# A change to a kernel

A Trainium2 kernel in Tile for eight cores. Each change is traced through the code before it is run; then its result is given, and at the end why.

## The inputs

From the reference program:

~~~python
kernel_name = 'mk_cond_resid_d4_seqx_r2_b9a6c9'
~~~

The reference program's inputs, by name, type and shape, before any split over the cores:

~~~text
x: bfloat16 [128, 128, 2048]
cond_128: bfloat16 [128, 128]
fside_S_0: bfloat16 [128]
L0_cond_weight: bfloat16 [128, 32, 9]
L0_cond_c_weight: bfloat16 [128, 128]
L1_cond_W0: bfloat16 [128, 128]
L1_cond_b0: bfloat16 [128]
L1_cond_W1: bfloat16 [128, 128]
L1_cond_b1: bfloat16 [128]
L1_cond_W2: bfloat16 [128, 8]
L1_cond_b2: bfloat16 [8]
L1_cond_weight: bfloat16 [8, 128, 128, 1]
L1_cond_bias_k: bfloat16 [8, 128]
L2_cond_W0: bfloat16 [128, 128]
L2_cond_b0: bfloat16 [128]
L2_cond_W1: bfloat16 [128, 128]
L2_cond_b1: bfloat16 [128]
L2_cond_W2: bfloat16 [128, 8]
L2_cond_b2: bfloat16 [8]
L2_cond_weight: bfloat16 [8, 128, 128, 1]
L2_cond_bias_k: bfloat16 [8, 128]
L3_cond_weight: bfloat16 [128, 32, 9]
L3_cond_c_weight: bfloat16 [128, 128]
~~~

## The kernel

This version passes the check below.

~~~python
from contextlib import ExitStack
from concourse import bass, mybir
from concourse.libnrt import ArmIdentity, get_dma_mask_from_physical
from concourse.masks import make_identity
NB = 18
NSLOT = 4
NRING = 9
NARMS = 128
L = 2048
H = L // 4
BF = mybir.dt.bfloat16
F32 = mybir.dt.float32
ACTF = mybir.ActivationFunctionType
ALU = mybir.AluOpType
AX = mybir.AxisListType
ET = mybir.EngineType
def input_shard_spec():
    return {}
def _routes():
    arms = [ArmIdentity(k, n=NARMS) for k in range(NARMS)]
    return {a.logical: a for a in arms}
def kernel(tc, ins, outs):
    nc = tc.nc
    out = outs[0]
    x = ins["x"]
    with ExitStack() as es:
        pool = es.enter_context(tc.tile_pool(name="keep", bufs=1))
        pbig = es.enter_context(tc.tile_pool(name="pbig", bufs=6, space=bass.MemoryType.PSUM))
        psml = es.enter_context(tc.tile_pool(name="psml", bufs=2, space=bass.MemoryType.PSUM))
        def ps_small(shape, dt, name):
            return psml.tile(shape, dt, name=name, tag="psml")
        def pbig_tile(name, shape=(128, H), dt=F32):
            return pbig.tile(list(shape), dt, name=name, tag="pbig")
        def sb(name, shape, dt=BF, tag=None):
            return pool.tile(shape, dt, name=name, tag=tag or name)
        def pair(name, shape, dt=BF):
            return [sb(f"{name}{i}", shape, dt) for i in range(2)]
        rbuf = sb("rbuf", [128, NSLOT, 7, L])
        o_ring = [sb(f"o{i}", [128, L]) for i in range(NRING)]
        xn = pair("xn", [128, L])
        X_t = pair("X", [128, 4, 514])
        P_t = pair("P", [128, 4, 514])
        y_t = pair("y", [128, 4, H])
        acc_t = pair("acc", [128, 128], F32)
        acc_odd = sb("acc_odd", [128, 128], F32)
        m0_t = pair("m0", [128, 128])
        m1_t = pair("m1", [128, 128])
        MT_t = pair("MT", [128, 128])
        bm_t = pair("bm", [128, 4], F32)
        ident = sb("ident", [128, 128])
        cond = sb("cond", [128, 128])
        W0 = pair("W0", [128, 128])
        W1 = pair("W1", [128, 128])
        W2 = sb("W2", [128, 2, 8])
        brow = sb("brow", [1, 5, 128])
        b2row = sb("b2row", [1, 2, 8])
        bk = sb("bk", [16, 2, 128])
        wn = pair("wn", [128, 32, 9])
        wp = pair("wp", [128, 16, 32])
        cw = pair("cw", [128, 128])
        wk = pair("wk", [128, 8, 128])
        w2T = sb("w2T", [128, 8, 128])
        Wt = pair("Wt", [128, 12, 128])
        onesb = sb("onesb", [16, 128])
        warm = sb("warm", [1, 8], F32)
        S = sb("S", [128, 4, 32])
        G = sb("G", [128, 4], F32)
        condT = sb("condT", [128, NB])
        bias = sb("bias", [128, 2, NB], F32)
        ex = sb("ex", [128, 2, 2, 8], F32)
        att = sb("att", [128, 2, NB, 8], F32)
        rs = sb("rs", [128, 2, 2], F32)
        bkT = sb("bkT", [128, 2, 8], F32)
        NR = NB - 2
        bv = sb("bv", [128, 2, 2], F32)
        b1v = sb("b1v", [128, NB])
        b2rep = sb("b2rep", [128, 4, NB], F32)
        dg = o_ring[NRING - 1][:].rearrange("p (i k c) -> p i k c", i=2, k=8)
        zeros = o_ring[0]
        ident_sq = ident[:, 0:128]
        def x_at(r):
            return o_ring[r + 3] if r in (2, 3) else xn[r % 2]
        def load_x(r, p, lo=0, hi=L):
            b = p * 2 + r if r < 2 else p * 16 + (r - 2)
            nc.sync.dma_start(
                out=x_at(r)[:, lo:hi], in_=x[bass.ds(b, 1), :, lo:hi].rearrange("o c l -> (o c) l")
            )
        def slot(r):
            return r if r < NRING else 2 + (r - NRING) % (NRING - 2)
        def load_wk(i):
            nc.sync.dma_start(
                out=wk[i][:],
                in_=ins[f"L{i + 1}_cond_weight"][:, :, :, :].rearrange("k o i u -> o k (i u)"),
            )
        phys = _routes()
        mid, edge, head = H // 2, H // 2 + 16, H // 2 + 32
        es.enter_context(tc.manual_schedule())
        nc.vector.memset(zeros[:, 0:128], 0.0)
        nc.vector.memset(bk[:], 0.0)
        nc.scalar.dma_start(out=cond[:], in_=ins["cond_128"][:, :])
        nc.scalar.activation(warm[:], zeros[0:1, 0:8], ACTF.Gelu)
        nc.sync.dma_start(out=wn[0][:], in_=ins["L0_cond_weight"][:, :, :])
        for i in (0, 1):
            nc.scalar.dma_start(out=W0[i][:], in_=ins[f"L{i + 1}_cond_W0"][:, :])
        for i in (0, 1):
            nc.gpsimd.dma_start(out=brow[:, i, :], in_=ins[f"L{i + 1}_cond_b0"][:].unsqueeze(0))
        make_identity(nc, ident_sq)
        for i in (0, 1):
            nc.gpsimd.dma_start(out=brow[:, 2 + i, :], in_=ins[f"L{i + 1}_cond_b1"][:].unsqueeze(0))
        for i in (0, 1):
            nc.gpsimd.dma_start(out=b2row[:, i, :], in_=ins[f"L{i + 1}_cond_b2"][:].unsqueeze(0))
        nc.gpsimd.dma_start(out=brow[:, 4, :], in_=ins["fside_S_0"][:].unsqueeze(0))
        for i in (0, 1):
            nc.gpsimd.dma_start(out=bk[8 * i : 8 * i + 8, i, :], in_=ins[f"L{i + 1}_cond_bias_k"][:, :])
        pid = nc.partition_id()
        load_x(0, pid, 0, 4 * head)
        for i in (0, 1):
            nc.sync.dma_start(out=W1[i][:], in_=ins[f"L{i + 1}_cond_W1"][:, :])
        for i in (0, 1):
            nc.sync.dma_start(out=W2[:, i, :], in_=ins[f"L{i + 1}_cond_W2"][:, :])
        for i, ln in ((0, "L0"), (1, "L3")):
            nc.sync.dma_start(out=cw[i][:], in_=ins[f"{ln}_cond_c_weight"][:, :])
        load_x(0, pid, 4 * head, L)
        load_wk(0)
        nc.sync.dma_start(out=wn[1][:], in_=ins["L3_cond_weight"][:, :, :])
        load_wk(1)
        load_x(1, pid)
        load_x(2, pid)
        load_x(3, pid)
        nc.vector.memset(onesb[:], 1.0)
        for w in wp:
            nc.vector.memset(w[:, 0:3, :], 0.0)
            nc.vector.memset(w[:, 12:16, :], 0.0)
        for P in X_t + P_t:
            nc.vector.memset(P[:, :, 0:1], 0.0)
            nc.vector.memset(P[:, :, 513:514], 0.0)
        nc.vector.memset(G[:], 0.0)
        for g in range(4):
            nc.vector.memset(G[32 * g : 32 * g + 32, g : g + 1], 1.0)
        def warm_pe(n):
            pz = pbig_tile("pz", (128, 128))
            for _ in range(n):
                nc.tensor.matmul(pz[:], lhsT=zeros[:, 0:128], rhs=zeros[:, 0:128], start=True, stop=True)
        def evac(eng, o, i, b=None):
            if eng == "A":
                if b is None:
                    nc.scalar.copy(o, i)
                else:
                    nc.scalar.activation(o, i, ACTF.Identity, bias=b)
            elif b is None:
                nc.vector.tensor_copy(o, i)
            else:
                nc.vector.tensor_scalar(o, i, b, None, op0=ALU.add)
        def wp_fill(i, eng):
            eng.tensor_copy(wp[i][:, 3:12, :], wn[i][:].rearrange("p c t -> p t c"))
            eng.tensor_tensor(wp[i][:, 7, :], wp[i][:, 7, :], S[:, 0, :], op=ALU.add)
        def conv_weights(i, engs, groups=(0, 4, 8)):
            for a in groups:
                pw = pbig_tile("pw", (128, 4, 128), BF)
                for b in range(4):
                    nc.tensor.transpose(
                        pw[:, b, :],
                        wp[i][:, a + b : a + b + 4, :].rearrange("p t c -> p (t c)"),
                        ident_sq,
                    )
                evac(engs[a // 4], Wt[i][:, a : a + 4, :], pw[:])
        cwT = sb("cwT", [128, 2, 128], tag="wn0")
        def conv_bias_in():
            pc = ps_small([128, 2, 128], BF, "pc")
            for i in (0, 1):
                nc.tensor.transpose(pc[:, i, :], cw[i][:], ident_sq)
            nc.vector.tensor_copy(cwT[:], pc[:])
        def conv_bias():
            pb = ps_small([128, 2, NB], F32, "pb")
            for i in (0, 1):
                nc.tensor.matmul(pb[:, i, :], lhsT=cwT[:, i, :], rhs=condT[:], start=True, stop=False)
                nc.tensor.matmul(
                    pb[:, i, :], lhsT=brow[:, 4, :], rhs=onesb[0:1, 0:NB], start=False, stop=True
                )
            return pb
        def mlp(W, rhs, rows, h):
            ph = ps_small([128, 2, NB], F32, "ph")
            for i in (0, 1):
                nc.tensor.matmul(ph[:, i, :], lhsT=W[i][:], rhs=rhs(i), start=True, stop=False)
                nc.tensor.matmul(
                    ph[:, i, :], lhsT=brow[:, rows + i, :], rhs=onesb[0:1, 0:NB], start=False, stop=True
                )
            nc.scalar.activation(h[:], ph[:], ACTF.Gelu)
        def softmax_first(lg):
            v = lg[:, 0:32].rearrange("p (i r k) -> p i r k", i=2, r=2)
            mx = sb("mx", [128, 2, 2], F32)
            d = sb("d", [128, 2, 2, 8], F32)
            bb = sb("bb", [128, 2, 8], F32)
            nc.vector.tensor_copy(bb[:], lg[:, 32:48].rearrange("p (i k) -> p i k", i=2))
            nc.vector.tensor_tensor(
                d[:], v, bb[:].unsqueeze(2).broadcast_to([128, 2, 2, 8]), op=ALU.add
            )
            nc.vector.tensor_reduce(mx[:], d[:], axis=AX.X, op=ALU.max)
            nc.vector.tensor_tensor(
                d[:], d[:], mx[:].unsqueeze(3).broadcast_to([128, 2, 2, 8]), op=ALU.subtract
            )
            nc.scalar.activation(ex[:, :, 0:2, :], d[:], ACTF.Exp)
        def normalise_first(between):
            sm = sb("sm", [128, 2, 2], F32, tag="mx")
            nc.vector.tensor_reduce(sm[:], ex[:, :, 0:2, :], axis=AX.X, op=ALU.add)
            between[0]()
            nc.vector.reciprocal(rs[:], sm[:])
            between[1]()
            nc.vector.tensor_tensor(
                att[:, :, 0:2, :],
                ex[:, :, 0:2, :],
                rs[:].unsqueeze(3).broadcast_to([128, 2, 2, 8]),
                op=ALU.mult,
            )
        def mix_bias_first(one, two):
            pr = sb("pr", [128, 2, 2, 8], F32, tag="d")
            nc.vector.tensor_tensor(
                pr[:],
                att[:, :, 0:2, :],
                bkT[:].unsqueeze(2).broadcast_to([128, 2, 2, 8]),
                op=ALU.mult,
            )
            one()
            nc.vector.tensor_reduce(bv[:, :, 0:2], pr[:], axis=AX.X, op=ALU.add)
            two()
            return mix_bias_rows(bv[:], 0, 2)
        def mix_bias_rows(src, r0, n):
            nc.vector.tensor_copy(b1v[:, r0 : r0 + n], src[:, 0, :])
            gb = sb(f"gb{r0}", [128, 4, n])
            nc.vector.tensor_tensor(
                gb[:],
                G[:].unsqueeze(2).broadcast_to([128, 4, n]),
                src[:, 1, :].unsqueeze(1).broadcast_to([128, 4, n]),
                op=ALU.mult,
            )
            return gb
        def mix_bias_mm(gb, r0, n):
            p4 = ps_small([128, 4, n], F32, "p4")
            nc.tensor.matmul(p4[:], lhsT=S[:].rearrange("p a b -> p (a b)"), rhs=gb[:], start=True, stop=True)
            nc.vector.tensor_copy(b2rep[:, :, r0 : r0 + n], p4[:])
        def logits_rest(lg):
            for i in (0, 1):
                o = lg[0:NR, 8 * i : 8 * i + 8]
                nc.tensor.matmul(o, lhsT=h2[:, i, 2:NB], rhs=W2[:, i, :], start=True, stop=False)
                nc.tensor.matmul(o, lhsT=onesb[0:1, 0:NR], rhs=b2row[:, i, :], start=False, stop=True)
        aT = sb("aT", [NR, 2, 8])
        def softmax_rest(lg):
            v = lg[0:NR, 0:16].rearrange("p (i k) -> p i k", i=2)
            mx = sb("mxr", [NR, 2], F32)
            d = sb("dr", [NR, 2, 8], F32)
            nc.vector.tensor_reduce(mx[:], v, axis=AX.X, op=ALU.max)
            nc.vector.tensor_tensor(d[:], v, mx[:].unsqueeze(2).broadcast_to([NR, 2, 8]), op=ALU.subtract)
            nc.scalar.activation(d[:], d[:], ACTF.Exp)
            return d
        def normalise_rest(d, between=()):
            def step(n):
                if n < len(between):
                    between[n]()
            sm = sb("smr", [NR, 2], F32, tag="mxr")
            nc.vector.tensor_reduce(sm[:], d[:], axis=AX.X, op=ALU.add)
            step(0)
            rc = sb("rcr", [NR, 2], F32)
            nc.vector.reciprocal(rc[:], sm[:])
            step(1)
            nc.vector.tensor_tensor(aT[:], d[:], rc[:].unsqueeze(2).broadcast_to([NR, 2, 8]), op=ALU.mult)
            step(2)
            big = sb("big", [NR, 2, NR, 8])
            nc.vector.tensor_tensor(
                big[:],
                aT[:].unsqueeze(2).broadcast_to([NR, 2, NR, 8]),
                ident[0:NR, 0:NR].unsqueeze(1).unsqueeze(3).broadcast_to([NR, 2, NR, 8]),
                op=ALU.mult,
            )
            return big
        def spread_rest(big):
            prep = ps_small([128, 2, NR, 8], F32, "prep")
            nc.tensor.matmul(prep[:], lhsT=onesb[0:NR, :], rhs=big[:], start=True, stop=True)
            nc.vector.tensor_copy(att[:, :, 2:NB, :], prep[:])
        atT = sb("atT", [16, NR])
        def spread_bias():
            pat = ps_small([16, NR], BF, "pat")
            nc.tensor.transpose(pat[:], aT[:].rearrange("p i k -> p (i k)"), ident[0:NR, 0:NR])
            nc.vector.tensor_copy(atT[:], pat[:])
        def mix_bias_rest(atT):
            pbv = ps_small([128, 2, NR], F32, "pbv")
            for i in (0, 1):
                nc.tensor.matmul(pbv[:, i, :], lhsT=bk[:, i, :], rhs=atT[:], start=True, stop=True)
            return mix_bias_rows(pbv[:], 2, NR)
        def mats_bias_mm(r, o):
            for g in range(4):
                for j in range(4):
                    nc.tensor.matmul(
                        o[32 * j : 32 * j + 32, g : g + 1],
                        lhsT=m1_t[r % 2][:, 32 * g : 32 * g + 32],
                        rhs=b1v[:, r : r + 1],
                        start=True,
                        stop=True,
                    )
        def mats_mm(r, between=None):
            m0, m1, MT, bm = m0_t[r % 2], m1_t[r % 2], MT_t[r % 2], bm_t[r % 2]
            pm = ps_small([128, 132], F32, "pm")
            nc.tensor.matmul(pm[:, 0:128], lhsT=m0[:, 0:128], rhs=m1[:], start=True, stop=True)
            if between is None:
                mats_bias_mm(r, pm[:, 128:132])
                nc.scalar.copy(MT[:], pm[:, 0:128])
                nc.vector.tensor_tensor(bm[:], pm[:, 128:132], b2rep[:, :, r], op=ALU.add)
            else:
                nc.scalar.copy(MT[:], pm[:, 0:128])
                between()
                pmb = pbig_tile("pmb", (128, 4))
                mats_bias_mm(r, pmb[:])
                nc.vector.tensor_tensor(bm[:], pmb[:], b2rep[:, :, r], op=ALU.add)
        def stt_ops(r):
            ops = []
            for k in range(8):
                for i, w in ((0, wk[0]), (1, w2T)):
                    m = (m0_t, m1_t)[i][r % 2][:, 0:128]
                    acc = acc_t[i]
                    def op(i=i, k=k, w=w, m=m, acc=acc):
                        nc.vector.scalar_tensor_tensor(
                            m if k == 7 else acc[:],
                            w[:, k, :],
                            att[:, i, r, k : k + 1],
                            ident_sq if k == 0 else acc[:],
                            op0=ALU.mult,
                            op1=ALU.add,
                        )
                    ops.append(op)
            return ops
        queue = []
        def pop(n):
            for _ in range(min(n, len(queue))):
                queue.pop(0)()
        def poly_g(r, g, eng, lo=0, hi=H):
            ps = pbig_tile("psx")
            xv = x_at(r)[:].rearrange("p (m j) -> p j m", j=4)
            for j in range(4):
                nc.tensor.matmul(
                    ps[32 * j : 32 * j + 32, 0 : hi - lo],
                    lhsT=ident[:, 32 * g : 32 * g + 32],
                    rhs=xv[:, j, lo:hi],
                    start=True,
                    stop=True,
                )
            evac(eng, X_t[r % 2][:, g, 1 + lo : 1 + hi], ps[:, 0 : hi - lo])
        def conv_jp(i, r, jp, eng, lo=0, hi=H, between=None):
            src = (X_t, P_t)[i][r % 2]
            if i == 0:
                dst = y_t[r % 2][:, jp, lo:hi]
            else:
                dst = o_ring[slot(r)][:].rearrange("p (m j) -> p m j", j=4)[:, lo:hi, jp]
            ps = pbig_tile("psc")
            for s in range(3):
                for g in range(4):
                    nc.tensor.matmul(
                        ps[32 * g : 32 * g + 32, 0 : hi - lo],
                        lhsT=Wt[i][:, 4 * s - jp + 3, 32 * g : 32 * g + 32],
                        rhs=src[:, g, s + lo : s + hi],
                        start=s == 0,
                        stop=s == 2,
                    )
            if between is not None:
                between()
            evac(eng, dst, ps[:, 0 : hi - lo], bias[:, i, r : r + 1])
        def mix_g(r, g, eng, lo=0, hi=H):
            y, MT, bm = y_t[r % 2], MT_t[r % 2], bm_t[r % 2]
            ps = pbig_tile("psm")
            for j in range(4):
                nc.tensor.matmul(
                    ps[32 * j : 32 * j + 32, 0 : hi - lo],
                    lhsT=MT[:, 32 * g : 32 * g + 32],
                    rhs=y[:, j, lo:hi],
                    start=True,
                    stop=True,
                )
            evac(eng, P_t[r % 2][:, g, 1 + lo : 1 + hi], ps[:, 0 : hi - lo], bm[:, g : g + 1])
        def body(r, hi):
            def conv_in(jps):
                if r + 1 < hi:
                    for jp in jps:
                        conv_jp(0, r + 1, jp, "ADAA"[jp])
            for g in range(4):
                mix_g(r, g, "ADAA"[g])
                if g == 1:
                    pop(5)
            conv_in((0, 1))
            pop(3)
            for jp in range(4):
                conv_jp(1, r, jp, "ADAA"[jp])
                if jp == 1:
                    pop(5)
            conv_in((2,))
            pop(16)
            conv_in((3,))
            if r + 1 < hi:
                mats_mm(r + 1)
            if r + 2 < hi:
                for g in range(4):
                    poly_g(r + 2, g, "ADAA"[g])
                if r + 4 < hi:
                    load_x(r + 4, pid)
                queue.extend(stt_ops(r + 2))
        def body_half(r):
            for g in range(4):
                mix_g(r, g, "ADAD"[g])
            pop(3)
            conv_jp(0, r + 1, 0, "A")
            for lo in (0, mid):
                for jp in range(4):
                    conv_jp(1, r, jp, "AADA"[jp], lo, lo + mid)
                    if jp == 1:
                        pop(4)
            pop(16)
            for jp in range(1, 4):
                conv_jp(0, r + 1, jp, "ADAA"[jp])
            mats_mm(r + 1)
            for g in range(4):
                poly_g(r + 2, g, "ADAA"[g])
            load_x(r + 4, pid)
            queue.extend(stt_ops(r + 2))
        warm_pe(13)
        for g in range(4):
            q = slice(32 * g, 32 * g + 32)
            nc.vector.tensor_copy(S[q, :, :], ident[q, q].unsqueeze(1).broadcast_to([32, 4, 32]))
        wp_fill(0, nc.vector)
        pt = ps_small([128, 128], BF, "pt")
        nc.tensor.transpose(pt[:], cond[:], ident_sq)
        nc.vector.tensor_copy(condT[:, 0:2], pt[:, bass.ds(pid * 2, 2)])
        nc.vector.tensor_copy(condT[:, 2:NB], pt[:, bass.ds(pid * 16, 16)])
        warm_pe(5)
        h1 = sb("h1", [128, 2, NB])
        h2 = sb("h2", [128, 2, NB])
        lo0, lo1, lo2, lo3 = (0, head), (0, edge), (0, edge), (0, mid)
        hi0, hi1, hi2, hi3 = (head, H), (edge, H), (edge, H), (mid, H)
        def P(r, w, engs, gs=range(4)):
            for g in gs:
                poly_g(r, g, engs[g], *w)
        def C(r, w, engs, jps=range(4)):
            for jp in jps:
                conv_jp(0, r, jp, engs[jp], *w)
        def M(r, w, engs):
            for g in range(4):
                mix_g(r, g, engs[g], *w)
        def V(r, w, engs, at=None):
            for jp in range(4):
                conv_jp(1, r, jp, engs[jp], *w)
                if at and jp in at:
                    at[jp]()
        conv_weights(0, "D", (0,))
        mlp(W0, lambda i: condT[:], 0, h1)
        conv_weights(0, "-D", (4,))
        P(0, lo0, "AD", (0, 1))
        mlp(W1, lambda i: h1[:, i, :], 2, h2)
        nc.scalar.activation(warm[:], onesb[0:1, 0:8], ACTF.Exp)
        conv_weights(0, "--D", (8,))
        lg = ps_small([128, 48], F32, "lg")
        first = lg[:, 0:32].rearrange("p (i r k) -> p i r k", i=2, r=2)
        for i in (0, 1):
            for r in (0, 1):
                nc.tensor.matmul(
                    first[:, i, r, :],
                    lhsT=h2[:, i, r : r + 1].broadcast_to([128, 128]),
                    rhs=W2[:, i, :],
                    start=True,
                    stop=True,
                )
        nc.tensor.matmul(
            lg[:, 32:48], lhsT=onesb[0:1, :], rhs=b2row[:].rearrange("p i k -> p (i k)"), start=True, stop=True
        )
        softmax_first(lg)
        conv_bias_in()
        P(0, lo0, "--DA", (2, 3))
        P(0, hi0, "AAAA")
        pb = conv_bias()
        halves = [(i, k) for i in (0, 1) for k in range(8)]
        def diag(sel, eng, r=0, dst=dg):
            for i, k in sel:
                e = ex[:, i, r, k : k + 1]
                o = dst[:, i, k, :] if r == 0 else dst[:, k, :]
                if eng == "A":
                    nc.scalar.activation(o, ident_sq, ACTF.Copy, scale=e)
                else:
                    v = nc.vector if eng == "D" else nc.gpsimd
                    v.tensor_scalar(o, ident_sq, e, None, op0=ALU.mult)
        diag(halves[14:16], "P")
        wp_fill(1, nc.gpsimd)
        diag(halves[13:14], "P")
        tmp = o_ring[NRING - 2][:, 0:1024].rearrange("p (k c) -> p k c", k=8)
        nc.gpsimd.tensor_tensor(
            tmp, wk[0][:], ex[:, 0, 1, :].unsqueeze(2).broadcast_to([128, 8, 128]), op=ALU.mult
        )
        nc.gpsimd.tensor_tensor(tmp[:, 0:4], tmp[:, 0:4], tmp[:, 4:8], op=ALU.add)
        nc.gpsimd.tensor_tensor(tmp[:, 0:2], tmp[:, 0:2], tmp[:, 2:4], op=ALU.add)
        nc.gpsimd.tensor_tensor(acc_t[0][:], tmp[:, 0], tmp[:, 1], op=ALU.add)
        diag(halves[0:3], "D")
        nc.vector.tensor_copy(bias[:], pb[:])
        diag(halves[3:9], "D")
        C(0, lo1, "AAAA")
        paa = ps_small([128, 128], F32, "paa")
        for k in range(8):
            nc.tensor.matmul(paa[:], lhsT=dg[:, 0, k, :], rhs=wk[0][:, k, :], start=k == 0, stop=k == 7)
        pk = ps_small([128, 16], F32, "pk")
        for i in (0, 1):
            nc.tensor.matmul(pk[:], lhsT=bk[:, i, :], rhs=ident[0:16, 0:16], start=i == 0, stop=i == 1)
        normalise_first([lambda k=k: diag(halves[k : k + 1], "D") for k in (9, 10)])
        diag(halves[11:13], "D")
        def fold(pa, i, r, m):
            nc.vector.scalar_tensor_tensor(
                m[:, 0:128], pa[:], rs[:, i, r : r + 1], ident_sq, op0=ALU.mult, op1=ALU.add
            )
        fold(paa, 0, 0, m0_t[0])
        nc.vector.tensor_copy(bkT[:], pk[:].rearrange("p (i k) -> p i k", i=2))
        pab = pbig_tile("pab", (128, 128))
        for k in range(8):
            nc.tensor.matmul(pab[:], lhsT=wk[1][:, k, :], rhs=dg[:, 1, k, :], start=k == 0, stop=k == 7)
        gb0 = mix_bias_first(lambda: fold(pab, 1, 0, m1_t[0]), lambda: None)
        conv_weights(1, "AD", (0, 4))
        def fill():
            conv_weights(1, "--A", (8,))
            mix_bias_mm(gb0, 0, 2)
        mats_mm(0, fill)
        q, qe = mid // 2, mid // 2 + 16
        M(0, (0, qe), "ADAD")
        M(0, (qe, edge), "ADAD")
        lg2 = ps_small([128, 16], F32, "lg2")
        logits_rest(lg2)
        V(0, (0, q), "ADAD")
        dr = softmax_rest(lg2)
        V(0, (q, mid), "ADAD")
        C(0, hi1, "ADAD")
        big = normalise_rest(dr)
        for a in (0, 4):
            pw = pbig_tile("pw2", (128, 4, 128), BF)
            for b in range(4):
                nc.tensor.transpose(pw[:, b, :], wk[1][:, a + b, :], ident_sq)
            evac("DA"[a // 4], w2T[:, a : a + 4, :], pw[:])
        M(0, hi2, "ADAD")
        P(1, lo0, "AAAA")
        nc.vector.scalar_tensor_tensor(
            m0_t[1][:, 0:128], acc_t[0][:], rs[:, 0, 1:2], ident_sq, op0=ALU.mult, op1=ALU.add
        )
        def second_op(k):
            acc = (acc_t[1], acc_odd)[k % 2]
            a1 = att[:, 1, 1, k : k + 1]
            if k == 1:
                nc.vector.tensor_scalar(acc[:], w2T[:, k, :], a1, None, op0=ALU.mult)
            else:
                nc.vector.scalar_tensor_tensor(
                    acc[:], w2T[:, k, :], a1, ident_sq if k == 0 else acc[:], op0=ALU.mult, op1=ALU.add
                )
        for k in range(3):
            second_op(k)
        second_op(3)
        V(0, (mid, mid + q), "AADA", {2: lambda: [second_op(k) for k in range(4, 6)]})
        V(0, (mid + q, H), "AADA", {2: lambda: [second_op(k) for k in range(6, 8)]})
        spread_rest(big)
        spread_bias()
        nc.vector.tensor_tensor(m1_t[1][:, 0:128], acc_t[1][:], acc_odd[:], op=ALU.add)
        queue.extend(stt_ops(2))
        def half_round(r, fill):
            C(r, lo1, "AAAA")
            pop(16 if r > 1 else 2)
            mats_mm(r)
            if r > 1:
                queue.extend(stt_ops(r + 1))
            fill[0]()
            M(r, lo2, "ADAD")
            pop(2)
            C(r, hi1, "AA", (0, 1))
            pop(1)
            if r == 1:
                V(r, (0, q), "AADA", {1: lambda: pop(1)})
                V(r, (q, mid), "AADA", {3: lambda: pop(2)})
            else:
                V(r, lo3, "AADA", {1: lambda: pop(1), 3: lambda: pop(2)})
            C(r, hi1, "--AA", (2, 3))
            fill[1]()
            M(r, hi2, "ADAD")
            pop(2)
            fill[2]()
            V(r, hi3, "AADA", {1: lambda: pop(2), 3: lambda: pop(2)})
        ctx = {}
        half_round(
            1,
            [
                lambda: P(1, hi0, "AADA"),
                lambda: (ctx.update(gb=mix_bias_rest(atT)), P(2, (0, H), "A", (0,))),
                lambda: (mix_bias_mm(ctx["gb"], 2, NR), P(2, (0, H), "-ADA", (1, 2, 3))),
            ],
        )
        nsem = 7 * NSLOT + NSLOT + 1 + 7 * 8
        with tc.collective(replica_groups=[list(range(8))], shared_outs=[rbuf[:]], sems=nsem) as cc:
            recv = [cc.sems[7 * k : 7 * k + 7] for k in range(NSLOT)]
            credit = cc.sems[7 * NSLOT : 8 * NSLOT]
            done = cc.sems[8 * NSLOT]
            early = cc.sems[8 * NSLOT + 1 :]
            npart = [4, 4, 2, 2, 2, 2]
            pre = [early[7 * k : 7 * k + 7] for k in range(8)]
            def parts(r):
                n = npart[r] if r < 6 else 1
                k = sum(m - 1 for m in npart[: r % NSLOT])
                sems = pre[k : k + n - 1] + [recv[r % NSLOT]]
                return [(slice(i * L // n, (i + 1) * L // n), sems[i]) for i in range(n)]
            def exchange(lo, hi, first, last):
                for arm in tc.SwitchCoreId(engines=[ET.Pool, ET.SP], n=NARMS):
                    rank = arm.logical % 8
                    base = arm.logical - rank
                    root = phys[base]
                    if rank != 0:
                        mask = get_dma_mask_from_physical(int(arm), int(root))
                        for r in range(lo, hi):
                            s = r % NSLOT
                            if r >= NSLOT:
                                cc.wait_inc(credit[s], 1, block_collective=True)
                            for c, sems in parts(r):
                                cc.remote_dma(
                                    rbuf[:, s, rank - 1, c],
                                    o_ring[slot(r)][:, c],
                                    remote_sem=sems[rank - 1],
                                    pid=root.pa.pnc,
                                    routing_id=root.pa.rid,
                                    dma_engine_mask=mask,
                                )
                        continue
                    peers = [phys[base + p] for p in range(1, 8)]
                    incs = [bin(get_dma_mask_from_physical(int(q), int(arm))).count("1") for q in peers]
                    sent = 0
                    for r in range(first, last):
                        s = r % NSLOT
                        for c, sems in parts(r):
                            if r < 2:
                                nc.sync.dma_start(out=out[r, :, c], in_=o_ring[r][:, c])
                            for p in range(1, 8):
                                b = 2 * p + r if r < 2 else 16 * p + r - 2
                                cc.wait_inc(sems[p - 1], incs[p - 1], acquire=[rbuf[:, s, p - 1, c]])
                                nc.sync.dma_start(out=out[b, :, c], in_=rbuf[:, s, p - 1, c])
                        if r + NSLOT < NB:
                            for p, q in enumerate(peers):
                                m = get_dma_mask_from_physical(int(arm), int(q))
                                cc.remote_sem_update(
                                    credit[s],
                                    pid=q.pa.pnc,
                                    routing_id=q.pa.rid,
                                    dma_engine_mask=m & -m,
                                    release=[rbuf[:, s, p, :]],
                                    local_sem=done,
                                )
                                sent += 1
                    if sent:
                        cc.wait_inc(done, sent, block_collective=True)
            cut = NRING
            with tc.If(pid > 0):
                load_x(4, pid)
                load_x(5, pid)
                half_round(
                    2,
                    [
                        lambda: None,
                        lambda: P(3, (0, H), "A", (0,)),
                        lambda: P(3, (0, H), "-ADA", (1, 2, 3)),
                    ],
                )
                C(3, (0, H), "AA", (0, 1))
                pop(16)
                mats_mm(3)
                C(3, (0, H), "--DA", (2, 3))
                P(4, (0, H), "ADAA")
                load_x(6, pid)
                queue.extend(stt_ops(4))
                for r in range(3, 6):
                    body_half(r)
                for r in range(6, cut):
                    body(r, NB)
            exchange(0, cut, 0, 0)
            last = cut + NRING - 2
            with tc.If(pid > 0):
                for r in range(cut, last):
                    body(r, NB)
            exchange(cut, last, 0, 0)
            with tc.If(pid > 0):
                for r in range(last, NB):
                    body(r, NB)
            exchange(last, NB, 0, NB)
~~~

## The check

Each version is built for the chip and then run in the instruction-level simulator with its race detector on. The run must end, and the outputs must be finite and agree with the reference within bounds. A version can fail by a data race, a semaphore race, a deadlock, NaN or inf, wrong values, a read of memory that it has not written, or a refusal by the build. The simulator fills memory that was never written with NaN and refuses most reads of bytes that still belong to an earlier tile. Tile gives a tile its slot at its first write; tiles of one tag take their slots in the order in which the code first writes them, while other ready work may be reordered; a deadlock over slots is found when the kernel is built.

## Change 1, to the kernel above

~~~diff
--- before.py
+++ after.py
@@ -126,7 +126,6 @@
         load_wk(1)
         load_x(1, pid)
         load_x(2, pid)
-        load_x(3, pid)
         nc.vector.memset(onesb[:], 1.0)
         for w in wp:
             nc.vector.memset(w[:, 0:3, :], 0.0)
@@ -482,6 +481,10 @@
                 else:
                     v = nc.vector if eng == "D" else nc.gpsimd
                     v.tensor_scalar(o, ident_sq, e, None, op0=ALU.mult)
+        nsem = 7 * NSLOT + NSLOT + 1 + 35
+        cc = es.enter_context(
+            tc.collective(replica_groups=[list(range(8))], shared_outs=[rbuf[:]], sems=nsem)
+        )
         diag(halves[14:16], "P")
         wp_fill(1, nc.gpsimd)
         diag(halves[13:14], "P")
@@ -521,14 +524,14 @@
         mats_mm(0, fill)
         q, qe = mid // 2, mid // 2 + 16
         M(0, (0, qe), "ADAD")
-        M(0, (qe, edge), "ADAD")
         lg2 = ps_small([128, 16], F32, "lg2")
         logits_rest(lg2)
+        C(0, hi1, "A", (0,))
         V(0, (0, q), "ADAD")
-        dr = softmax_rest(lg2)
+        M(0, (qe, edge), "ADAD")
+        C(0, hi1, "-AD", (1, 2))
         V(0, (q, mid), "ADAD")
-        C(0, hi1, "ADAD")
-        big = normalise_rest(dr)
+        C(0, hi1, "---A", (3,))
         for a in (0, 4):
             pw = pbig_tile("pw2", (128, 4, 128), BF)
             for b in range(4):
@@ -551,11 +554,9 @@
         for k in range(3):
             second_op(k)
         second_op(3)
-        V(0, (mid, mid + q), "AADA", {2: lambda: [second_op(k) for k in range(4, 6)]})
-        V(0, (mid + q, H), "AADA", {2: lambda: [second_op(k) for k in range(6, 8)]})
-        spread_rest(big)
-        spread_bias()
+        V(0, hi3, "AADA", {2: lambda: [second_op(k) for k in range(4, 8)]})
         nc.vector.tensor_tensor(m1_t[1][:, 0:128], acc_t[1][:], acc_odd[:], op=ALU.add)
+        big = normalise_rest(softmax_rest(lg2))
         queue.extend(stt_ops(2))
         def half_round(r, fill):
             C(r, lo1, "AAAA")
@@ -566,118 +567,129 @@
             fill[0]()
             M(r, lo2, "ADAD")
             pop(2)
+            fill[1]()
             C(r, hi1, "AA", (0, 1))
             pop(1)
-            if r == 1:
-                V(r, (0, q), "AADA", {1: lambda: pop(1)})
-                V(r, (q, mid), "AADA", {3: lambda: pop(2)})
-            else:
-                V(r, lo3, "AADA", {1: lambda: pop(1), 3: lambda: pop(2)})
+            V(r, lo3, "AADA", {1: lambda: pop(1), 3: lambda: pop(2)})
             C(r, hi1, "--AA", (2, 3))
-            fill[1]()
+            fill[2]()
             M(r, hi2, "ADAD")
             pop(2)
-            fill[2]()
+            fill[3]()
             V(r, hi3, "AADA", {1: lambda: pop(2), 3: lambda: pop(2)})
         ctx = {}
         half_round(
             1,
             [
-                lambda: P(1, hi0, "AADA"),
+                lambda: (P(1, hi0, "AA", (0, 1)), spread_rest(big), spread_bias()),
+                lambda: P(1, hi0, "--DA", (2, 3)),
                 lambda: (ctx.update(gb=mix_bias_rest(atT)), P(2, (0, H), "A", (0,))),
                 lambda: (mix_bias_mm(ctx["gb"], 2, NR), P(2, (0, H), "-ADA", (1, 2, 3))),
             ],
         )
-        nsem = 7 * NSLOT + NSLOT + 1 + 7 * 8
-        with tc.collective(replica_groups=[list(range(8))], shared_outs=[rbuf[:]], sems=nsem) as cc:
-            recv = [cc.sems[7 * k : 7 * k + 7] for k in range(NSLOT)]
-            credit = cc.sems[7 * NSLOT : 8 * NSLOT]
-            done = cc.sems[8 * NSLOT]
-            early = cc.sems[8 * NSLOT + 1 :]
-            npart = [4, 4, 2, 2, 2, 2]
-            pre = [early[7 * k : 7 * k + 7] for k in range(8)]
-            def parts(r):
-                n = npart[r] if r < 6 else 1
-                k = sum(m - 1 for m in npart[: r % NSLOT])
-                sems = pre[k : k + n - 1] + [recv[r % NSLOT]]
-                return [(slice(i * L // n, (i + 1) * L // n), sems[i]) for i in range(n)]
-            def exchange(lo, hi, first, last):
-                for arm in tc.SwitchCoreId(engines=[ET.Pool, ET.SP], n=NARMS):
-                    rank = arm.logical % 8
-                    base = arm.logical - rank
-                    root = phys[base]
-                    if rank != 0:
-                        mask = get_dma_mask_from_physical(int(arm), int(root))
-                        for r in range(lo, hi):
-                            s = r % NSLOT
-                            if r >= NSLOT:
-                                cc.wait_inc(credit[s], 1, block_collective=True)
-                            for c, sems in parts(r):
-                                cc.remote_dma(
-                                    rbuf[:, s, rank - 1, c],
-                                    o_ring[slot(r)][:, c],
-                                    remote_sem=sems[rank - 1],
-                                    pid=root.pa.pnc,
-                                    routing_id=root.pa.rid,
-                                    dma_engine_mask=mask,
-                                )
-                        continue
-                    peers = [phys[base + p] for p in range(1, 8)]
-                    incs = [bin(get_dma_mask_from_physical(int(q), int(arm))).count("1") for q in peers]
-                    sent = 0
-                    for r in range(first, last):
+        recv = [cc.sems[7 * k : 7 * k + 7] for k in range(NSLOT)]
+        credit = cc.sems[7 * NSLOT : 8 * NSLOT]
+        done = cc.sems[8 * NSLOT]
+        early = cc.sems[8 * NSLOT + 1 :]
+        pre = [early[7 * k : 7 * k + 7] for k in range(5)]
+        cols = [slice(0, L // 2), slice(L // 2, L)]
+        qcols = [slice(0, L // 4), slice(L // 4, L // 2)]
+        def parts(r):
+            s = r % NSLOT
+            if r == 0:
+                return [(qcols[0], pre[0]), (qcols[1], pre[4]), (cols[1], recv[0])]
+            if r < 6:
+                return [(cols[0], pre[s]), (cols[1], recv[s])]
+            return [(slice(0, L), recv[s])]
+        def stores(r):
+            if r > 0:
+                return [(p, c, [sems]) for c, sems in parts(r) for p in range(r > 1, 8)]
+            a, b, h = parts(0)
+            first = [(p, c, [sems]) for c, sems in (a, b) for p in range(4)]
+            rest = [(p, cols[0], [a[1], b[1]]) for p in range(4, 8)]
+            return first + rest + [(p, h[0], [h[1]]) for p in range(8)]
+        def exchange(lo, hi, first, last):
+            for arm in tc.SwitchCoreId(engines=[ET.Pool, ET.SP], n=NARMS):
+                rank = arm.logical % 8
+                base = arm.logical - rank
+                root = phys[base]
+                if rank != 0:
+                    mask = get_dma_mask_from_physical(int(arm), int(root))
+                    for r in range(lo, hi):
                         s = r % NSLOT
+                        if r >= NSLOT:
+                            cc.wait_inc(credit[s], 1, block_collective=True)
                         for c, sems in parts(r):
-                            if r < 2:
-                                nc.sync.dma_start(out=out[r, :, c], in_=o_ring[r][:, c])
-                            for p in range(1, 8):
-                                b = 2 * p + r if r < 2 else 16 * p + r - 2
-                                cc.wait_inc(sems[p - 1], incs[p - 1], acquire=[rbuf[:, s, p - 1, c]])
-                                nc.sync.dma_start(out=out[b, :, c], in_=rbuf[:, s, p - 1, c])
-                        if r + NSLOT < NB:
-                            for p, q in enumerate(peers):
-                                m = get_dma_mask_from_physical(int(arm), int(q))
-                                cc.remote_sem_update(
-                                    credit[s],
-                                    pid=q.pa.pnc,
-                                    routing_id=q.pa.rid,
-                                    dma_engine_mask=m & -m,
-                                    release=[rbuf[:, s, p, :]],
-                                    local_sem=done,
-                                )
-                                sent += 1
-                    if sent:
-                        cc.wait_inc(done, sent, block_collective=True)
-            cut = NRING
-            with tc.If(pid > 0):
-                load_x(4, pid)
-                load_x(5, pid)
+                            cc.remote_dma(
+                                rbuf[:, s, rank - 1, c],
+                                o_ring[slot(r)][:, c],
+                                remote_sem=sems[rank - 1],
+                                pid=root.pa.pnc,
+                                routing_id=root.pa.rid,
+                                dma_engine_mask=mask,
+                            )
+                    continue
+                peers = [phys[base + p] for p in range(1, 8)]
+                incs = [bin(get_dma_mask_from_physical(int(q), int(arm))).count("1") for q in peers]
+                sent = 0
+                for r in range(first, last):
+                    s = r % NSLOT
+                    for p, c, sems in stores(r):
+                        if p == 0:
+                            nc.sync.dma_start(out=out[r, :, c], in_=o_ring[r][:, c])
+                            continue
+                        b = 2 * p + r if r < 2 else 16 * p + r - 2
+                        for sem in sems:
+                            cc.wait_inc(sem[p - 1], incs[p - 1], acquire=[rbuf[:, s, p - 1, c]])
+                        nc.sync.dma_start(out=out[b, :, c], in_=rbuf[:, s, p - 1, c])
+                    if r + NSLOT < NB:
+                        for p, q in enumerate(peers):
+                            m = get_dma_mask_from_physical(int(arm), int(q))
+                            cc.remote_sem_update(
+                                credit[s],
+                                pid=q.pa.pnc,
+                                routing_id=q.pa.rid,
+                                dma_engine_mask=m & -m,
+                                release=[rbuf[:, s, p, :]],
+                                local_sem=done,
+                            )
+                            sent += 1
+                if sent:
+                    cc.wait_inc(done, sent, block_collective=True)
+        cut = NRING
+        with tc.If(pid > 0):
+            load_x(3, pid)
+            load_x(4, pid)
+            load_x(5, pid)
+            for r in (2, 3):
                 half_round(
-                    2,
+                    r,
                     [
+                        lambda: P(r + 1, (0, H), "A", (0,)),
                         lambda: None,
-                        lambda: P(3, (0, H), "A", (0,)),
-                        lambda: P(3, (0, H), "-ADA", (1, 2, 3)),
+                        lambda: P(r + 1, (0, H), "-A", (1,)),
+                        lambda: P(r + 1, (0, H), "--DA", (2, 3)),
                     ],
                 )
-                C(3, (0, H), "AA", (0, 1))
-                pop(16)
-                mats_mm(3)
-                C(3, (0, H), "--DA", (2, 3))
-                P(4, (0, H), "ADAA")
-                load_x(6, pid)
-                queue.extend(stt_ops(4))
-                for r in range(3, 6):
-                    body_half(r)
-                for r in range(6, cut):
-                    body(r, NB)
-            exchange(0, cut, 0, 0)
-            last = cut + NRING - 2
-            with tc.If(pid > 0):
-                for r in range(cut, last):
-                    body(r, NB)
-            exchange(cut, last, 0, 0)
-            with tc.If(pid > 0):
-                for r in range(last, NB):
-                    body(r, NB)
-            exchange(last, NB, 0, NB)
+            load_x(6, pid)
+            C(4, (0, H), "AA", (0, 1))
+            pop(16)
+            mats_mm(4)
+            C(4, (0, H), "--DA", (2, 3))
+            P(5, (0, H), "ADAA")
+            load_x(7, pid)
+            queue.extend(stt_ops(5))
+            for r in range(4, 6):
+                body_half(r)
+            for r in range(6, cut):
+                body(r, NB)
+        exchange(0, cut, 0, 0)
+        last = cut + NRING - 2
+        with tc.If(pid > 0):
+            for r in range(cut, last):
+                body(r, NB)
+        exchange(cut, last, 0, 0)
+        with tc.If(pid > 0):
+            for r in range(last, NB):
+                body(r, NB)
+        exchange(last, NB, 0, NB)
~~~

### Trace

**Step 1. The diff, hunk by hunk.**
- Prologue: `load_x(3, pid)` leaves. It filled `o_ring[6]`.
- Before `diag(halves[14:16], "P")`: `cc` is entered through `es`, and `nsem` falls from 89 to 68.
- After `mats_mm(0, fill)`: `M(0,(qe,edge))`, `C(0,hi1)` and the V pieces are reordered. `softmax_rest` and `normalise_rest` leave. The hunk's pieces use `lg2` (tag psml), `y_t[0]` and `P_t[0]`.
- After `second_op(3)`: the two V halves become one. `spread_rest(big)` and `spread_bias()` leave, and `normalise_rest(softmax_rest(lg2))` enters before `queue.extend(stt_ops(2))`.
- `half_round`: four fills instead of three. Round 1's fill[0] now holds `spread_rest` and `spread_bias`, which write `att[:, :, 2:NB]` and `atT`.
- Exchange: new `parts`, new `stores`, five `pre` groups.
- The If block: `load_x(3)` moves in, rounds 2 and 3 are half rounds, and `body_half` covers 4 and 5.

**Step 2. Does x of round 3 arrive before it is read?** `x_at(3)` is `o_ring[6]`. The first read is `P(r + 1, (0, H), "A", (0,))` with r=2, inside `tc.If(pid > 0)` and after `load_x(3, pid)`. `tmp` lies in `o_ring[7]` and `dg` in `o_ring[8]`, so neither meets it. Round 6 writes `o_ring[6]` after P(3) has read it in program order. No fault here.

**Step 3. Reordering in round 0.** With H=512: mid=256, edge=272, head=288, q=128, qe=144. `V(0,(0,q))` reads P columns up to s+hi-1 = 129, which is m=128. `M(0,(0,qe))` wrote m up to 143. `V(0,(q,mid))` reads up to m=256, and `M(0,(qe,edge))`, now before it, wrote up to 271. `V(0, hi3)` comes after `M(0, hi2)`, which wrote 272..511. `C(0,hi1)` in pieces "A", "-AD" and "---A" covers jp 0, 1, 2 and 3 before `M(0,hi2)`. Every column is produced first.

**Step 4. Does `lg2` survive until `softmax_rest`?** Tag psml has two slots. Between `logits_rest(lg2)` and `softmax_rest(lg2)` the tiles written are psc, psm, pw2 and psx, all of tag pbig. No psml tile is written in between. The first one afterwards is `pm` in `mats_mm(1)`, then `prep` and `pat`.

**Step 5. Who writes `att` for row 2 before its first read?** `att` has two writers. `normalise_first` writes `att[:, :, 0:2, :]`. `spread_rest` writes rows 2 to 17 with `nc.vector.tensor_copy(att[:, :, 2:NB, :], prep[:])`. No memset touches `att`.

The readers of row 2 are the ops of `stt_ops(2)`, through `att[:, i, r, k : k + 1]`. They enter the queue at `queue.extend(stt_ops(2))`, before `half_round(1, ...)` is called.

Round 1 then runs:
- `C(r, lo1, "AAAA")`
- `pop(16 if r > 1 else 2)`, which at r=1 is `pop(2)`
- `mats_mm(r)`
- `fill[0]()`, which runs P(1) for g 0 and 1, then `spread_rest(big)`

The line `pop(16 if r > 1 else 2)` lies between the hunks and is unchanged. The queue was empty before the extend, because nothing earlier extends it. So `pop(2)` issues exactly (i=0,k=0) and (i=1,k=0). These VectorE instructions read `att[:, 0, 2, 0:1]` and `att[:, 1, 2, 0:1]`.

In the old order `spread_rest(big)` stood before `queue.extend(stt_ops(2))`. Now its copy is traced after both reads.

**Step 6. Could ordering save the read?** Dependencies are taken from the access history in traced order. A read traced before the write gives a write-after-read edge, which holds the copy behind the two reads. The kernel is also under `tc.manual_schedule()`. Both instructions and the copy are on VectorE, whose queue is strict FIFO by the Trainium skill's page on the tensor engine. The read therefore precedes the write on every schedule.

Could the bytes hold something else? `att` is in pool `keep` with a tag of its own, so no earlier tile shares its slot by tag. Its rows 2 to 17 have never been written, and the simulator holds NaN there.

The ops compute `w * att + ident` into `acc_t[0]` and `acc_t[1]`. Every later op for row 2 accumulates on these. `m0_t[0]` and `m1_t[0]` for round 2 would follow. All cores execute this code, since it stands before `tc.If(pid > 0)`. This is a certain fault.

**Step 7. The rest of round 1.** `mix_bias_rest(atT)` is in fill[2], after `spread_bias` in fill[0]. `P(1,hi0)` for g 0,1 and then 2,3 in fill[1] precedes `C(r, hi1, ...)`. `M(1, lo2)` reads y up to 271, which `C(1, lo1)` wrote. These hold.

**Step 8. Rounds 2 to 5.** Round 1 pops 2+2+1+1+2+2+2+2=14 ops, so `pop(16)` in round 2 empties the remaining two before `mats_mm(2)`. Then `stt_ops(3)` is queued, and the lambdas read the loop variable within their own trip. After the loop the queue holds the last 4 ops of `stt_ops(4)`, which `pop(16)` drains before `mats_mm(4)`. `load_x(6)` reuses `xn[0]` after P(4), and `load_x(7)` reuses `xn[1]` after P(5). `body_half(4)` then finds `stt_ops(5)` queued. Consistent.

**Step 9. Exchange semaphores.** 28+4+1+35 = 68 matches `pre` with 5 groups of 7. Round 0 uses pre[0], pre[4] and recv[0]; round 1 pre[1], recv[1]; round 4 pre[0], recv[0] after a credit. Round 0's waits for p of 4 to 7 take both quarters before one half-row store, so `a[1]` and `b[1]` are each waited once per peer. In `stores`, `range(r > 1, 8)` starts at 0 for r=1 and at 1 for r≥2, as the local store needs. The first acquire names the whole half while only a quarter has landed, yet the store follows the second wait. How the checker treats that acquire is not shown in the printed lines.

**Step 10. Weighing.** The early entry of `cc` and the wide acquire are only open questions. The `pop(2)` read of `att` row 2 before `spread_rest` is certain, is on every core, and comes before any exchange. It is a read of memory never written. The forecast is a failure at those two VectorE instructions, classed as the unwritten read.

Verdict before the run: it reads memory that it has not written, or goes out of bounds (chance of passing: 4 in 100).

### Result

The version read memory that it had not written, or went out of bounds.

~~~text
concourse.bass_interp.WorkerFailure: Worker process crashed during simulation: 1 (exit code 1), 2 (exit code 1), 3 (exit code 1), 4 (exit code 1), 5 (exit code 1), 6 (exit code 1), 7 (exit code 1), 8 (exit code 1)
Worker 1 raised RuntimeError: Attempt to read data for sbuf tensor att_160 (id: 63) accessed memory that's uninitialized
(The other workers' errors are in this exception's `raised`, and on stderr.)
~~~

## Trying a fix

Step 5 found it: `att_160` (id: 63), "uninitialized" in worker 1's message, is `att`, whose row 2 round 1's opening `pop(2)` reads before `spread_rest` in `fill[0]`. That pop must issue nothing; the new place of `spread_rest` stays, and later pops follow it.

~~~diff
--- before.py
+++ after.py
@@ -561,5 +561,5 @@
         def half_round(r, fill):
             C(r, lo1, "AAAA")
-            pop(16 if r > 1 else 2)
+            pop(16 if r > 1 else 0)
             mats_mm(r)
             if r > 1:
~~~

The first op of `stt_ops(2)` now follows `spread_rest`, so row 2 of `att` is written. Round 1 then pops 2+1+1+2+2+2+2 = 12 ops, and `pop(16)` in round 2 drains the other 4 before `mats_mm(2)`. No tile or semaphore count changes. The remaining risk is what the crash hid: the early entry of `cc`, and the half-row acquire over two quarter counts. Both look sound, so a pass is likely. Chance of passing: 85 in 100.

The patched version passed the check.

The run confirms that the first ops of `stt_ops(2)` now follow `spread_rest(big)`, and that no further fault was hidden; the patched version was not run on a chip. The patch cures the fault. It gives up the two queued VectorE ops that stood ahead of `mats_mm(1)`; they go later in round 1, and 4 ops instead of 2 are left for `pop(16)` in round 2. The moves of change 1 all stay. No hunk was tested alone.

## Why change 1 failed

The deciding rule comes from the check: a VectorE read of bytes never written stops the run. In the kernel before change 1 the same `pop(2)` was safe, because `spread_rest(big)` stood before `queue.extend(stt_ops(2))`, so no queued op could be issued ahead of the copy.

A chip would be harmed too (not run): VectorE is strict FIFO by the skill page, so both ops would take stale bytes into `acc_t` as attention weights.

The trace in hindsight. Steps 5 and 6 decided it: the first found the two row-2 reads ahead of `spread_rest`, the second closed off any rescue by reordering.

The recount agrees: 14 pops in round 1 of the failing version, 28+4+1+35 = 68 semaphores, and columns up to m=128 and m=256 in step 3.

Step 9 left the wide acquire open. Those lines also stand in the patched version, which passes, so the check accepts them; in those lines `cc.wait_inc` only declares a coming count, and this core's later accesses of the buffers in `acquire=` wait for it, so the store waits for both counts. The early entry of `cc`, the other question left open in step 10, likewise passes there.

To carry over. When a change moves the writer of a buffer later, past a point where deferred operations are queued, run the queue by hand and check every pop between the old and new place, the unchanged ones included, for a reader of those bytes.
